# A change to a kernel

A Trainium2 kernel in raw Bass. Each change is traced through the code before it is run; then its result is given, and at the end why.

## The inputs

The reference program's inputs, by name, type and shape:

~~~text
x: float32 [1250, 1024]
src: int32 [20000]
dst: int32 [20000]
L0_gnn_W: float32 [1024, 1024]
L0_gnn_b: float32 [1024]
L0_mix_Wq: float32 [1024, 1024]
L0_mix_bq: float32 [1024]
L0_mix_Wk: float32 [1024, 1024]
L0_mix_bk: float32 [1024]
L0_mix_Wv: float32 [1024, 1024]
L0_mix_bv: float32 [1024]
L0_mix_Wo: float32 [1024, 1024]
L0_mix_bo: float32 [1024]
L0_mix_P: float32 [16, 64, 64]
L0_ffn_Wg: float32 [8, 1024, 128]
L0_ffn_Wu: float32 [8, 1024, 128]
L0_ffn_Wd: float32 [8, 128, 1024]
L0_ffn_Wr: float32 [1024, 8]
L0_ffn_temperature: float32 [1]
~~~

## The kernel

This version passes the check below. Parts that the changes do not touch are left out, as marked.

~~~python
from contextlib import ExitStack
import concourse.bass as bass
import numpy as np
from concourse import mybir
F32 = mybir.dt.float32
F32R = mybir.dt.float32r
F16 = mybir.dt.float16
I32 = mybir.dt.int32
ALU = mybir.AluOpType
ACT = mybir.ActivationFunctionType
AX_X = mybir.AxisListType.X
RMAX = bass.bass_isa.ReduceOp.max
# ... lines 13 to 15 left out
NT = (N + P - 1) // P
NP = NT * P
KC = D // P
W = D // 2
# ... lines 20 to 22 left out
NCH = (E_EDGES + 4 * P - 1) // (4 * P) * 4
# ... lines 24 to 40 left out
CHUNKS = ((0, 512), (512, 1024), (1024, 1250))
QW = (512, 512, 256)
# ... lines 43 to 58 left out
def _job_ids():
# ... lines 60 to 75 left out
    return {n: k for k, n in enumerate(names)}
JOB = _job_ids()
JOBS_DVE = {n: k for k, n in enumerate(n for n in JOB if n[0] != "q")}
# ... lines 79 to 89 left out
def gps_layer(nc, x, src, dst, wk_nat, wq_nat, pbd, bk_col, bq_col, wv_pan, bv, wh_pan, bh, wo_t, bo,
              wgu_pan, wd_pan, wr_t, temp, out):
    ctx = ExitStack()
    with ctx:
        def at(name, shape, dt, off):
            return nc.alloc_sbuf_tensor_at(name, shape, dt, offset=off)
        def sem(name):
            return ctx.enter_context(nc.semaphore(name))
# ... lines 98 to 163 left out
        mixR = [[at(f"mix{p}{j}R", [P, W], F32, off) for j, off in enumerate(mix_off[p])] for p in range(2)]
        mixL = [[at(f"mix{p}{j}L", [P, W], F32R, off) for j, off in enumerate(mix_off[p])] for p in range(2)]
# ... lines 166 to 174 left out
        cR = [at(f"cR{k}", [P, NT, P], F32, off) for k, off in enumerate(coff)]
        cL = [at(f"cL{k}", [P, NT, P], F32R, off) for k, off in enumerate(coff)]
        cH = [at(f"cH{k}", [P, NT, P], F32R, off + 5120) for k, off in enumerate(coff)]
# ... lines 178 to 193 left out
        wdH = [at(f"wd{q}H", [P, 4, W], F32R, off) for q, off in enumerate(
            (OW0, OW0 + 16384, OH, OH + 16384, OX + 20480, OW1, OW1 + 16384))]
        wdL = [at(f"wd{q}L", [P, 4, W], F32R, off) for q, off in enumerate(
            (OW0 + 8192, OW0 + 24576, OH + 8192, OH + 24576, OX + 28672, OW1 + 8192, OW1 + 24576))]
        hx_off = ((OS, OS + 8192, OS + 4096), (OS + 2048, OS + 6144, OX + 36864))
        hxH = [[at(f"hx{s}{k}H", [P, 4, P], F32R, off) for k, off in enumerate(hx_off[s])] for s in range(2)]
        hxL = [[at(f"hx{s}{k}L", [P, 4, P], F32R, off + 2048) for k, off in enumerate(hx_off[s])] for s in range(2)]
# ... lines 201 to 226 left out
        O_LOADS = ((0, 1, 0), (1, 2, 1), (2, 3, 2), (3, 4, 3), (4, 5, 12), (5, 10, 4), (10, 13, 9), (13, 14, 1),
                   (14, 15, 2), (15, 16, 3), (16, 17, 0), (17, 20, 4))
        O_LANDING = (0, 1, 2, 3, 5, 4, 5, 1, 2, 3, 0, 4)
        def ob(d):
            first, last, room = next(load for load in O_LOADS if load[0] <= d < load[1])
            room += d - first
            return ob_few[:, room, :] if room < 4 else ob_many[:, room - 4, :] if room < 12 else ob_fifth[:]
        def ob_in(d):
            n = next(n for n, load in enumerate(O_LOADS) if load[0] <= d < load[1])
# ... lines 236 to 251 left out
        MIX_MADE = ((1, 3), (3, 5), (0, 2), (2, 4))
        def down_out(d):
            return (0, d) if d < NT else (1, (d - HALF) % NT)
        ps = nc.alloc_psum_tensor("ps", [P, 8 * BANK], F32)
        def bank(b, n=BANK):
            return ps[:, b * BANK:b * BANK + n]
        def job_bank(name):
            return bank(2 + JOB[name] % 3)
# ... lines 260 to 266 left out
        in_w = [[sem(f"in_w{k}_{piece}") for piece in range(4)] for k in range(2)]
# ... lines 268 to 288 left out
        in_gu = [[sem(f"in_gu{k}_{g}") for g in range(2)] for k in range(2)]
        in_d = [sem(f"in_d{k}") for k in range(2)]
        wd_st = [sem(f"wd_st_{part}") for part in ("hi", "lo")]
# ... lines 292 to 296 left out
        ln_step = sem("ln_step")
        ln_sqrt = sem("ln_sqrt")
        xn_done = sem("xn_done")
        xn_right = sem("xn_right")
        t1_done = sem("t1_done")
        xh_done = sem("xh_done")
        xl_done = sem("xl_done")
        pan_hi = sem("pan_hi")
        pan_lo = sem("pan_lo")
        mm_done = sem("mm_done")
        ev = sem("ev")
        eq = sem("eq")
        fold_hi = sem("fold_hi")
        bias_mm = sem("bias_mm")
        bias_ev = sem("bias_ev")
        edge_step = sem("edge_step")
        range_mm = sem("range_mm")
        hot_ready = sem("hot_ready")
        hot_used = sem("hot_used")
        rest_ready = [sem(f"rest_ready{p}") for p in range(2)]
        rest_used = [sem(f"rest_used{p}") for p in range(2)]
        win_out = sem("win_out")
        acc_step = sem("acc_step")
        k_ready = sem("k_ready")
        kv_done = sem("kv_done")
        kvf = sem("kvf")
        kv_hi = sem("kv_hi")
        kv_lo = sem("kv_lo")
        deg_mm = sem("deg_mm")
# ... lines 326 to 332 stand in the diff
        h_hi = sem("h_hi")
        h_lo = sem("h_lo")
        c_own = sem("c_own")
        c_hi = sem("c_hi")
        c_lo = sem("c_lo")
        x_in = [sem(f"x_in{hf}") for hf in range(2)]
        a_done = sem("a_done")
        a_dr = sem("a_dr")
        x1s = sem("x1s")
        x2n = sem("x2n")
        t2_done = sem("t2_done")
        x2h = sem("x2h")
        x2l = sem("x2l")
        z_mm = sem("z_mm")
        z_out = sem("z_out")
        zs_mm = sem("zs_mm")
        rt = sem("rt")
        rt_act = sem("rt_act")
        wT_mm = sem("wT_mm")
        wT_out = sem("wT_out")
        gu_hi = sem("gu_hi")
        gu_lo = sem("gu_lo")
        gate_mm = sem("gate_mm")
        up_mm = sem("up_mm")
        silu_done = sem("silu_done")
        prod_step = sem("prod_step")
        wd_mix = sem("wd_mix")
        wd_hi = sem("wd_hi")
        wd_lo = sem("wd_lo")
# ... lines 362 to 379 left out
        def drained(name):
            if name[0] == "q":
                return eq, name[1] + 1
            return ev, JOBS_DVE[name] + 1
        def made(name):
            return mm_done, JOB[name] + 1
# ... lines 386 to 391 left out
        block = ctx.enter_context(nc.Block())
        @block.sync
        def _(sp):
# ... lines 395 to 400 left out
            def load_fold(f, kc):
                n = fold_index(f, kc)
                if n >= 2:
                    sp.wait_ge(*made(("fold", (n - 2) // KC, (n - 2) % KC)))
# ... lines 405 to 442 left out
            sp.wait_ge(*made(("v", 0, NT - 1)))
            load_panel(0, wv_pan[1])
            sp.wait_ge(*drained(("v", 0, NT - 1)))
# ... lines 446 to 451 left out
            sp.wait_ge(*drained(("k", 0, NT - 1)))
# ... lines 453 to 467 left out
            def load_wo(g):
                if g >= 2:
                    sp.wait_ge(*made(("m", g - 2, 1)))
# ... lines 471 to 473 left out
            def store_m(g, h):
                k = 2 * g + h
                sp.wait_ge(*drained(("m", g, h)))
                sp.dma_start(m_d[h, 0, :, M_ROWS[g], :], mH[:, k % 2, :].bitcast(F32)).then_inc(m_st[k % 2], 16)
                sp.dma_start(m_d[h, 1, :, M_ROWS[g], :], mL[:, k % 2, :].bitcast(F32)).then_inc(m_st[k % 2], 16)
            def store_mixed(n):
                k, (j, q) = n // 4, MIX_MADE[n % 4]
                sp.wait_ge(wd_hi, n + 1)
                sp.dma_start(mt_d[q - 2, 0, :, k, :], mixH[:].bitcast(F32)).then_inc(wd_st[0], 16)
                sp.wait_ge(wd_lo, n + 1)
                if n:
                    sp.wait_ge(wd_st[1], 16 * n)
                sp.dma_start(mt_d[q - 2, 1, :, k, :], mixL[k % 2][j][:].bitcast(F32)).then_inc(wd_st[1], 16)
            def store_q(j):
                m, c = j // 3, j % 3
                first, last = CHUNKS[c][0], CHUNKS[c][0] + QW[c]
                sp.wait_ge(eq, j + 1)
                if c == 2:
                    sp.wait_ge(pads, 2)
                sp.dma_start(qT_d[m, :, first:last], qF[c][:, 0:QW[c]]).then_inc(q_st[c], 16)
            for g in range(2):
                load_wo(g)
            sp.wait_ge(deg_mm, 1)
            sp.wait_ge(*drained(("k", 1, NT - 1)))
            sp.dma_start(bhb[:], bh.to_broadcast([P, D])).then_inc(in_bh, 16)
            for j in range(24):
                if 1 <= j <= KC - 2:
                    load_fold(3, j + 1)
                if j == 2:
                    sp.wait_ge(dg, 1)
                    sp.dma_start(deg_d.rearrange("(g c) -> g c", g=4), drow[:]).then_inc(deg_way, 16)
                if j == 3:
                    sp.wait_ge(deg_way, 16)
                    with nc.allow_non_contiguous_dma(reason="1280 degrees"):
                        sp.dma_start(dtmp[:, 0, :], deg_d.rearrange("(t q) -> q t", q=P)).then_inc(deg_way, 16)
                if j == 12:
                    sp.wait_ge(*made(("q", 11)))
# ... lines 511 to 519 stand in the diff
                    store_mixed(j - KC - 4)
            store_q(23)
            sp.wait_ge(*made(("q", 23)))
            load_panel(1, wh_pan[1])
            for n in range(12, 16):
                store_mixed(n)
            for p in range(2):
                sp.wait_ge(m_st[p], 32 * KC)
            def load_own(t):
                sp.dma_start(own[:, t % 4, :], c_d[t, :, t * P:(t + 1) * P]).then_inc(in_own[t % 4], 16)
            def load_mix_panel(q):
                blocks = slice(0 if q == 0 else 4, 4 if q == 0 else 8)
                for part in range(2):
                    source = mt_d[q - 2, part] if 2 <= q < 6 else m_d[q // 6, part, :, blocks, :]
                    sp.dma_start((mwH, mwL)[part][q % 2][:].bitcast(F32), source).then_inc(in_w[0][2 * (q % 2) + part], 16)
            def load_q(t):
                sp.wait_ge(*made(("h", 1, t)))
                cols = slice(t * P, (t + 1) * P)
                for k in range(2):
                    sp.dma_start(qR[k][:, :, cols], qT_d[4 * k:4 * k + 4, :, cols].rearrange("k q n -> q k n"))\
                      .then_inc(in_q[t // HALF], 16)
            for w in range(NWIN - 3, NWIN):
                sp.wait_ge(c_st[w % 3], 16 * (w // 3 + 1))
            for t in range(4):
                load_own(t)
            for n in range(NT):
                sp.wait_ge(c_own, n + 1)
                sp.dma_start(c_d[n, :, n * P:(n + 1) * P], own[:, n % 4, :]).then_inc(own_st, 16)
                if n + 4 < NT:
# ... lines 549 to 552 left out
            sp.wait_ge(*made(("h", 0, NT - 1)))
# ... lines 554 to 568 left out
            sp.wait_ge(*drained(("h", 1, NT - 1)))
            sp.wait_ge(h_lo, 2 * NT)
            sp.wait_ge(wd_st[0], 256)
            sp.wait_ge(wd_st[1], 256)
# ... lines 573 to 603 left out
            for i in range(2 * NT):
# ... lines 605 to 614 left out
                elif 13 <= i < 2 * NT - 2:
# ... lines 616 to 621 left out
            def load_wb(n):
# ... lines 623 to 625 left out
                first, last = CHUNKS[c]
                sp.dma_start(wB[n % 2][:, 0:last - first], wx_d[e:e + 1, first:last].to_broadcast([P, last - first]))\
# ... lines 628 to 631 left out
            def store_down(k, part):
                sp.wait_ge((wd_hi, wd_lo)[part], 16 + k + 1)
                sp.dma_start(wd_d[MADE[k] - 2, part], (wdH, wdL)[part][1][:].bitcast(F32)).then_inc(wd_st[part], 16)
# ... lines 635 to 637 left out
            def make_panels(n):
# ... lines 639 to 646 left out
                if n == 8:
                    store_down(1, 1)
                    sp.wait_ge(wd_st[0], 256 + 32)
# ... lines 650 to 658 left out
                if n == 14:
# ... lines 660 to 662 left out
                    sp.wait_ge(wd_st[1], 256 + 80)
# ... lines 664 to 670 left out
            def load_o(n):
                (first, last, room), (hf, t) = O_LOADS[n], down_out(O_LOADS[n][0])
                target = ob(first).unsqueeze(1) if last - first == 1 else ob_many[:, room - 4:room - 4 + last - first, :]
                source = x1_d[t:t + last - first, :, hf * W:(hf + 1) * W].rearrange("t q n -> q t n")
# ... lines 675 to 681 left out
            sp.wait_ge(wd_st[0], 256 + 80)
# ... lines 683 to 707 left out
        @block.gpsimd
        def _(pool):
# ... lines 710 to 714 left out
            def panel_lo(k, pieces=range(4)):
                for piece in pieces:
# ... lines 717 to 719 left out
                    pool.tensor_tensor(wL[k][:, kcs, :], wR[k][:, kcs, :], wH[k][:, kcs, :].bitcast(F32),
                                       ALU.subtract).then_inc(pan_lo, 1)
# ... lines 722 to 725 left out
            pool.wait_ge(consts, 7)
            pool.affine_select(out=qmask[:], in_=qmask[:], compare_op=ALU.is_ge, fill=0.0, base=0,
                               pattern=[[-WIN, 4]], channel_multiplier=1).then_inc(consts, 1)
            pool.wait_ge(consts, 8)
            pool.affine_select(out=qmask[:], in_=qmask[:], compare_op=ALU.is_ge, fill=0.0, base=WIN - 1,
                               pattern=[[WIN, 4]], channel_multiplier=-1).then_inc(consts, 1)
            for m, pattern, base, channel in ((iota[:], [[1, SRCG]], 0, 0), (iotaW[:], [[1, NWIN]], 0, 0),
                                              (rowid[:], [[P, NT]], 0, 1), (chunk[:, :, 0], [[P, 2]], -1000, 1),
                                              (chunk[:, :, 1], [[P, 2]], 1, 1)):
                pool.iota(m, pattern, base=base, channel_multiplier=channel,
                          allow_small_or_imprecise_dtypes=True).then_inc(consts, 1)
            w = 0
            for n in sorted(set(SHARE), reverse=True):
                pool.memset(share[:, w:w + SHARE.count(n)], float(n)).then_inc(consts, 1)
                w += SHARE.count(n)
            pool.wait_ge(in_bias, 32)
            wr3 = wr[:].rearrange("q (k e) -> q k e", e=NEXP)
            pool.tensor_copy(wrs[:, :, 0:NEXP], wr3).then_inc(wrs_ok, 1)
            pool.wait_ge(wrs_ok, 1)
            pool.tensor_tensor(wrs[:, :, NEXP:2 * NEXP], wr3, wrs[:, :, 0:NEXP].bitcast(F32), ALU.subtract)\
                .then_inc(wrs_ok, 1)
            split[0] += 4
            for w in range(NWIN):
                if w:
                    pool.wait_ge(acc_step, w)
                pool.wait_ge(win_out, w + 1)
                pool.tensor_tensor(acc[:], acc[:], cw[:, w % 3, :], ALU.add).then_inc(acc_step, 1)
            def wo_low(g):
# ... lines 754 to 772 stand in the diff
                pool.tensor_copy(mixH[:], mixR[k % 2][block_of][:]).then_inc(wd_hi, 1)
                pool.wait_ge(wd_hi, n + 1)
                pool.tensor_tensor(mixL[k % 2][block_of][:], mixR[k % 2][block_of][:], mixH[:].bitcast(F32), ALU.subtract)\
                    .then_inc(wd_lo, 1)
            pool.wait_ge(kv_done, 2 * NT)
            pool.memset(kvF1[:], 0.0).then_inc(pads, 1)
            pool.wait_ge(hot_used, SEEN[NWIN])
            pool.wait_ge(acc_step, NWIN)
            for w in range(NWIN - 3, NWIN):
                pool.wait_ge(c_st[w % 3], 16 * (w // 3 + 1))
            pool.memset(qF[2][:, CHUNKS[2][1] - CHUNKS[2][0]:QW[2]], 0.0).then_inc(pads, 1)
# ... lines 784 to 798 stand in the diff
            for t in range(NT):
                pool.wait_ge(in_own[t % 4], 16 * (t // 4 + 1))
                pool.tensor_tensor(own[:, t % 4, :], own[:, t % 4, :], ident[:], ALU.add).then_inc(c_own, 1)
            def add_earlier(s, d):
                g, r = d // HALF - 1, d % HALF
                pool.wait_ge(*room_in(s, d))
                pool.wait_ge(u_ok, 2 * HALF * s + (0, HALF, 0)[g] + r + 1)
                earlier = u3(s, r) if g == 1 else u2[s][:, r]
                pool.tensor_tensor(room(s, d), room(s, d), earlier, ALU.add).then_inc(o_sum, 1)
            for d in range(HALF, 2 * NT):
                add_earlier(0, d)
            def add_bias(d):
                pool.wait_ge(d_dr, d + 1)
                pool.tensor_tensor(room(0, d), room(0, d), by4(bob[:, W:D]), ALU.add).then_inc(x_in[1], 1)
            def count_low(i):
                k = C_ROOM[i]
                pool.wait_ge(c_hi, i + 1)
                pool.tensor_tensor(cL[k][:], cR[k][:], cH[k][:].bitcast(F32), ALU.subtract).then_inc(c_lo, 1)
            count_low(0)
            count_low(1)
            pool.wait_ge(in_bo, 16)
            for i in range(2 * NT):
                if i < NT:
                    add_bias(NT + i)
                if i + 2 < 2 * NT:
                    count_low(i + 2)
            def gu_low(e):
                p = e % 2
                for g in range(2):
                    pool.wait_ge(gu_hi, 2 * e + g + 1)
                    pool.tensor_tensor(guL[:, p, g], guR[:, p, g], guH[:, p, g].bitcast(F32), ALU.subtract)\
                        .then_inc(gu_lo, 1)
            def mixed_panel(k):
                first, second, target, op = ((0, 1, 1, ALU.subtract), (1, 2, 1, ALU.add), (0, 1, 0, ALU.subtract),
                                             (0, 1, 1, ALU.subtract))[k]
                if k != 2:
                    pool.wait_ge(in_d[0], 16 * (2, 3, 3, 4)[k])
                pool.tensor_tensor(wdq[target][:], wdq[first][:], wdq[second][:], op).then_inc(wd_mix, 1)
            def panel_low(k):
                source, high, low = ((0, 1, 1), (1, 1, 1), (1, 1, 1), (0, 1, 1), (1, 1, 1), (1, 0, 0), (3, 1, 1))[k]
                pool.wait_ge(wd_hi, 16 + k + 1)
# ... lines 840 to 846 stand in the diff
            pool.wait_ge(a_done, 2 * NT)
            for k in range(2):
                pool.memset(hT[k][:, :, N:NP], 0.0).then_inc(pads, 1)
            gu_low(2)
            mixed_panel(0)
            panel_low(0)
            panel_low(1)
            gu_low(3)
            mixed_panel(1)
            panel_low(2)
            mixed_panel(2)
            gu_low(4)
            panel_low(3)
            gu_low(5)
            mixed_panel(3)
            panel_low(4)
            gu_low(6)
            panel_low(5)
            panel_low(6)
            gu_low(7)
            for d in range(HALF, 2 * NT):
                add_earlier(1, d)
        @block.scalar
        def _(act):
            act.dma_start(xb[:, 0, W:D], x[0][:, W:D]).then_inc(in_x[0], 16)
            first_panel(act, 0)
            first_panel(act, 2)
            act.dma_start(xb[:, 2, :], x[2]).then_inc(in_x[2], 16)
# ... lines 875 to 892 left out
            def fold_high(f, kc):
                name = ("fold", f, kc)
                act.wait_ge(*made(name))
                act.activation(wH[(1, 1, 0, 1)[f]][:, kc, :], job_bank(name), ACT.Copy).then_inc(fold_hi, 1)
# ... lines 897 to 935 left out
            def features(hf, t):
                act.wait_ge(*drained(("k", hf, t)))
# ... lines 938 to 951 left out
            def q_feature(j):
                m, c, name = j // 3, j % 3, ("q", j)
                n = CHUNKS[c][1] - CHUNKS[c][0]
                act.wait_ge(*made(name))
# ... lines 956 to 959 left out
                act.activation(qF[c][:, 0:n], job_bank(name)[:, 0:n], ACT.Relu, scale=1.0 / HD ** 0.5,
                               bias=bqf[:, m:m + 1]).then_inc(eq, 1)
            def wo_high(g):
                act.wait_ge(in_wo[g % 2], 16 * (g // 2 + 1))
                if g >= 2:
                    act.wait_ge(*made(("m", g - 2, 1)))
                act.activation(woH[g % 2][:], woR[g % 2][:], ACT.Copy).then_inc(wo_hi, 1)
            def m_high(g, h):
                k, name = 2 * g + h, ("m", g, h)
                act.wait_ge(*made(name))
                if k >= 2:
                    act.wait_ge(m_st[k % 2], 32 * (k // 2))
                act.activation(mH[:, k % 2, :], job_bank(name), ACT.Copy).then_inc(m_hi, 1)
# ... lines 973 to 997 left out
            def h_high(hf, t):
                if (hf, t) == (0, 8):
                    act.wait_ge(wd_st[1], 256)
                act.wait_ge(*drained(("h", hf, t)))
# ... lines 1002 to 1008 left out
            def token_high(s, i):
# ... lines 1010 to 1012 left out
                elif q == 0:
                    act.wait_ge(prod_step, 24)
                elif q in (1, 4):
# ... lines 1016 to 1019 left out
                if s == 0 and i == 0:
                    act.wait_ge(own_st, 160)
                    act.wait_ge(wd_st[0], 256)
                    act.wait_ge(wd_lo, 16)
                if s == 0 and i == 1:
                    act.wait_ge(wd_st[1], 256)
# ... lines 1026 to 1089 left out
            def z_evac(k):
                first, last = ((0, 4), (4, 7), (7, 10))[k]
                act.wait_ge(z_mm, k + 1)
                if k == 0:
                    act.wait_ge(c_lo, 2 * NT)
                act.wait_ge(a_done, 2 * NT)
                act.activation(zTs[:, first * P:last * P], bank((4, 7, 4)[k])[0:2 * NEXP, 0:(last - first) * P],
                               ACT.Copy).then_inc(z_out, 1)
            z_evac(0)
            z_evac(1)
            for h in range(2):
                x2_hi(NT - 1, h)
            z_evac(2)
            for g in range(2):
                gu_high(1, g)
            def gate(n):
                c = n % 3
                cols = CHUNKS[c][1] - CHUNKS[c][0]
                act.wait_ge(gate_mm, n + 1)
                if n >= 2:
                    act.wait_ge(prod_step, 2 * (n - 2) + 2)
                act.activation(sil[:, n % 2, 0:cols], bank(PAIR[n % 4][0], cols), ACT.Silu).then_inc(silu_done, 1)
            def panel_high(k):
                source, target = ((0, 1), (1, 1), (1, 1), (0, 1), (1, 1), (1, 0), (3, 1))[k]
                if k == 0:
                    act.wait_ge(in_d[0], 32)
                elif k == 5:
                    act.wait_ge(in_d[0], 80)
# ... lines 1118 to 1124 stand in the diff
                    act.wait_ge(wd_st[0], 256 + 80)
                if k:
                    act.wait_ge(wd_lo, 16 + (k if k < 6 else 5))
                act.activation(wdH[target][:], wdq[source][:], ACT.Copy).then_inc(wd_hi, 1)
            act.wait_ge(rt, 5)
            act.activation(r_inh, r_c, ACT.Exp, scale=-1.0).then_inc(rt_act, 1)
            act.wait_ge(rt, 10)
            act.activation(r_w, r_dist, ACT.Exp, scale=-1.0 / 0.1).then_inc(rt_act, 1)
            act.activation(r_fb, r_dist, ACT.Exp, scale=-1.0 / 0.3).then_inc(rt_act, 1)
            act.wait_ge(wT_mm, 1)
            act.activation(wT[:], bank(4)[0:NT * NEXP, 0:P], ACT.Copy).then_inc(wT_out, 1)
            gate(0)
            for n in range(24):
                e, c = n // 3, n % 3
                if n + 1 < 24:
                    gate(n + 1)
                if c == 2 and e + 2 < NEXP:
                    for g in range(2):
                        gu_high(e + 2, g)
                if n in (3, 4, 7, 9, 12, 15, 16):
                    panel_high((3, 4, 7, 9, 12, 15, 16).index(n))
                if n in (20, 21):
                    token_high(1, n - 20)
            for i in range(2, 7 * HALF):
                token_high(1, i)
                if 3 <= i < 3 + HALF:
                    first_product_out(1, i - 3)
        @block.vector
        def _(dve):
# ... lines 1154 to 1158 left out
            def refine(value, y, t, out_y, step, s):
# ... lines 1160 to 1163 left out
                dve.tensor_scalar(t, t, -0.5, 1.5, ALU.mult, ALU.add).then_inc(step, 1)
# ... lines 1165 to 1167 left out
            def refine_row(value, y, t, out_y, step, s):
                dve.tensor_scalar(t, y, y, value, ALU.mult, ALU.mult).then_inc(step, 1)
                dve.wait_ge(step, s + 1)
                dve.tensor_scalar(t, t, -0.5, 1.5, ALU.mult, ALU.add).then_inc(step, 1)
# ... lines 1172 to 1174 left out
            def ln1_stats(t):
# ... lines 1176 to 1182 left out
                dve.tensor_scalar(st[:, 14:15], st[:, 13:14], EPS, None, ALU.add).then_inc(ln_step, 1)
# ... lines 1184 to 1193 left out
            def x_low(t, halves=range(2)):
                for h in halves:
                    dve.wait_ge(xh_done, 2 * t + h + 1)
                    cols = (slice(None), slice(4 * h, 4 * h + 4), slice(t * P, (t + 1) * P))
                    dve.tensor_tensor(xnL[cols], t1_bank(t, h).rearrange("q (k n) -> q k n", k=4),
                                      xnH[cols].bitcast(F32), ALU.subtract).then_inc(xl_done, 1)
            def v_out(hf, t):
                name = ("v", hf, t)
                dve.wait_ge(*made(name))
# ... lines 1203 to 1206 left out
                dve.tensor_tensor(vst[:, t, :], job_bank(name), bvb[:], ALU.add).then_inc(ev, 1)
            def k_out(hf, t):
                name = ("k", hf, t)
                dve.wait_ge(*made(name))
# ... lines 1211 to 1214 left out
                dve.tensor_tensor(ktmp[:, t % 2, :], job_bank(name), kbb[:], ALU.add).then_inc(ev, 1)
            def fold_low(f, kc):
                name, w = ("fold", f, kc), (1, 1, 0, 1)[f]
                dve.wait_ge(fold_hi, fold_index(f, kc) + 1)
                dve.tensor_tensor(wL[w][:, kc, :], job_bank(name), wH[w][:, kc, :].bitcast(F32), ALU.subtract)\
                   .then_inc(ev, 1)
            def edges_convert():
# ... lines 1222 to 1226 left out
                edge(dve.tensor_tensor(dmin[:], dmin[:], d5F[:], ALU.add))
                assert es[0] == EDGE_MIN
            def edges_keys():
# ... lines 1230 to 1234 left out
                for g in (2, 3):
                    edge(dve.scalar_tensor_tensor(out=srcG[:], in0=srcF[:], scalar=float(g * SRCG), in1=srcG[:],
                                                  op0=ALU.is_ge, op1=ALU.add))
                edge(dve.scalar_tensor_tensor(out=key2[:, 0:NCH], in0=srcG[:], scalar=-float(SRCG), in1=srcF[:],
                                              op0=ALU.mult, op1=ALU.add))
                edge(dve.scalar_tensor_tensor(out=key1[:, 0:NCH], in0=srcG[:], scalar=float(WIN), in1=d31F[:],
                                              op0=ALU.mult, op1=ALU.add))
                edge(dve.scalar_tensor_tensor(out=key1[:, 0:NCH], in0=d5F[:], scalar=512.0, in1=key1[:, 0:NCH],
                                              op0=ALU.mult, op1=ALU.add))
# ... lines 1244 to 1259 left out
            def edges_row():
                dve.wait_ge(range_mm, 3)
                edge(dve.tensor_scalar(row4[:, 0, :], bank(5)[0:1, 0:NWIN], 1000.0, float(NCH - 1), ALU.add, ALU.min))
                edge(dve.tensor_tensor(row4[:, 2, :], row4[:, 0, :], share[:], ALU.add))
                edge(dve.scalar_tensor_tensor(out=row4[:, 1, :], in0=row4[:, 2, :], scalar=1.0,
                                              in1=bank(5)[0:1, NWIN:2 * NWIN], op0=ALU.add, op1=ALU.max))
# ... lines 1266 to 1272 left out
            dve.tensor_scalar(xn[:, 0, W:D], xb[:, 0, W:D], lnw[:, 0, 18:19], lnw[:, 0, 19:20], ALU.mult, ALU.add)\
# ... lines 1274 to 1302 left out
            def hot_pair(target1, target2, w, column, ready):
                dve.tensor_scalar(target1, iota[:, 0:P], key1[:, column], -512.0 * w, ALU.subtract, ALU.is_equal)
                dve.tensor_scalar(target2, iota[:], key2[:, column], None, ALU.is_equal).then_inc(ready, 1)
            def one_hots(w, begin, end):
                dve.load(span, rng[0:1, w, :])
                first = dve.snap(span[0], min_val=0, max_val=NCH - 1)
                stop = dve.snap(span[1], min_val=2, max_val=NCHX - 1)
                closes = end == SEEN[w + 1]
                def counted(n):
                    if n >= RING:
                        dve.wait_ge(hot_used, n - RING + 1)
                    hot_pair(hot1[:, n % RING, :], hot2[:, n % RING, :], w, bass.ds(first + (n - SEEN[w]), 1), hot_ready)
# ... lines 1315 to 1319 left out
                with dve.Fori(first + SHARE[w], stop) as j:
# ... lines 1321 to 1323 left out
                    dve.reg_add(rests[p], rests[p], 1)
                counted(end - 1)
            def kv_out(hf):
                target = (kvF0, kvF1)[hf]
                dve.wait_ge(kv_done, (hf + 1) * NT)
                if hf:
                    dve.wait_ge(pads, 1)
                for k in range(2):
                    own = slice(k * HD, (k + 1) * HD)
                    dve.tensor_copy(target[own, :, own], bank(5, 4 * HD).rearrange("q (g m) -> q g m", g=4)[own, :, :])\
                       .then_inc(kvf, 1)
            for s in range(NT, 4 * NT):
                t = s % NT
                if s == NT + 1:
                    dve.wait_ge(xn_done, NT)
                    dve.wait_ge(t1_done, 2 * NT)
                for portion in PORTIONS.get(s, ()):
                    one_hots(*portion)
                if NT + 4 <= s < NT + 8:
                    kcs = slice(2 * (t - 4), 2 * (t - 4) + 2)
                    dve.wait_ge(pan_hi, t + 1)
                    dve.tensor_tensor(wL[0][:, kcs, :], wR[0][:, kcs, :], wH[0][:, kcs, :].bitcast(F32), ALU.subtract)\
                       .then_inc(pan_lo, 1)
                if s // NT % 2:
                    k_out(s // NT // 2, t)
                else:
                    if t == 0:
                        kv_out(0)
# ... lines 1352 to 1366 stand in the diff
            for j in range(24):
                if j < KC:
                    fold_low(3, j)
                else:
                    m_low((j - KC) // 2, (j - KC) % 2)
                if j == 0:
                    for hf in range(2):
                        own = slice(4 * hf, 4 * hf + 4)
                        dve.wait_ge(kv_hi, hf + 1)
                        dve.tensor_tensor(kvL[:, own, :], (kvF0, kvF1)[hf][:], kvH[:, own, :].bitcast(F32), ALU.subtract)\
                           .then_inc(kv_lo, 1)
                if j == 1:
                    dve.wait_ge(deg_mm, 1)
                    dve.tensor_scalar(drow[:], bank(6)[0:4, 0:SRCG], 1.0, None, ALU.add).then_inc(dg, 1)
                if j == 5:
                    dve.wait_ge(deg_way, 32)
                    dve.tensor_reduce(degi[:, 0:1], dtmp[:, 0, :], AX_X, ALU.max).then_inc(dg_max, 1)
                if j == 8:
                    dve.wait_ge(dg_sqrt, 1)
                    dve.reciprocal(dtmp[:, 2, :], dtmp[:, 1, :]).then_inc(dg, 1)
                    dve.wait_ge(dg, 2)
                    refine(dtmp[:, 0, :], dtmp[:, 2, :], dtmp[:, 3, :], dis[:], dg, 2)
                    dve.wait_ge(dg_max, 2)
                    dve.tensor_scalar(flag[:], degi[:, 1:2], float(EXACT_COUNT), None, ALU.is_gt).then_inc(dg_max, 1)
            def h_out(hf, t):
                name, k = ("h", hf, t), hf * NT + t
                dve.wait_ge(*made(name))
                if k >= 2:
                    dve.wait_ge(h_hi, k - 1)
                dve.tensor_tensor(htmp[:, t % 2, :], job_bank(name), bhb[:, hf * W:(hf + 1) * W], ALU.add)\
                   .then_inc(ev, 1)
            def h_low(hf, t):
                dve.wait_ge(h_hi, hf * NT + t + 1)
                if (hf, t) == (0, 0):
                    dve.wait_ge(wd_st[1], 192)
                if (hf, t) == (0, 4):
                    dve.wait_ge(wd_st[0], 256)
                    dve.wait_ge(wd_lo, 16)
                if (hf, t) == (0, 7):
                    dve.wait_ge(wd_st[1], 256)
# ... lines 1407 to 1412 left out
                dve.scalar_tensor_tensor(out=low, in0=source, scalar=dis[:, t:t + 1], in1=high.bitcast(F32),
                                         op0=ALU.mult, op1=ALU.subtract).then_inc(h_lo, 1)
            def token_low(s, i):
                dve.wait_ge(hx_hi, 7 * HALF * s + i + 1)
                dve.tensor_tensor(hxL[s][i % 3][:], hx_source(s, i), hxH[s][i % 3][:].bitcast(F32), ALU.subtract)\
                   .then_inc(hx_lo, 1)
            def first_sums(s, r):
                if s == 0:
                    dve.wait_ge(in_q[1], 32 * HALF)
                dve.tensor_tensor(hs1[s][:, r], tokens(s, 0, r + HALF), tokens(s, 1, r + HALF), ALU.add).then_inc(hs, 1)
                dve.wait_ge(hs, 4 * HALF * s + 2 * r + 1)
                dve.tensor_tensor(hs2[s][:, r], hs1[s][:, r], tokens(s, 0, r), ALU.subtract).then_inc(hs, 1)
            def third_sum(s, r):
                dve.tensor_tensor(tokens(s, 0, r + HALF), tokens(s, 0, r), tokens(s, 0, r + HALF), ALU.subtract).then_inc(hs, 1)
            def fourth_sum(s, r):
                dve.tensor_tensor(tokens(s, 1, r), tokens(s, 1, r), hs2[s][:, r], ALU.subtract).then_inc(hs, 1)
            def result(s, d, group):
# ... lines 1430 to 1433 left out
                dve.tensor_tensor(room(s, d), by4(down_bank(group, d % HALF)), room(s, d), ALU.add).then_inc(d_dr, 1)
            def product_out(s, j):
# ... lines 1436 to 1441 left out
                elif q == 2:
                    dve.wait_ge(p1_out, HALF * s + r + 1)
                    dve.tensor_tensor(u2[s][:, r], by4(down_bank(1, r)), u2[s][:, r], ALU.add).then_inc(u_ok, 1)
                elif q == 3:
                    dve.wait_ge(u_ok, 2 * HALF * s + r + 1)
                    dve.tensor_tensor(u3(s, r), by4(down_bank(2, r)), u2[s][:, r], ALU.add).then_inc(u_ok, 1)
# ... lines 1448 to 1474 left out
            def add_bias(t):
                dve.wait_ge(in_bo, 16)
                dve.wait_ge(d_dr, t + 1)
                dve.tensor_tensor(x1_rows(0, t), x1_rows(0, t), by4(bob[:, 0:W]), ALU.add).then_inc(x_in[0], 1)
            def add_sums(i):
# ... lines 1480 to 1482 left out
                dve.scalar_tensor_tensor(out=x1_rows(hf, t), in0=by4(bank(5 + i % 2)), scalar=dis[:, t:t + 1],
                                         in1=x1_rows(hf, t), op0=ALU.mult, op1=ALU.add).then_inc(a_dr, 1)
# ... lines 1485 to 1488 left out
            def ln2(t):
# ... lines 1490 to 1493 left out
                dve.tensor_scalar(st[:, 14:15], st[:, 13:14], EPS, None, ALU.add).then_inc(x1s, 1)
# ... lines 1495 to 1501 left out
            def x2_low(t):
                for h in range(2):
# ... lines 1504 to 1509 left out
                    dve.tensor_tensor(low, by4(bank(2 * (t % 2) + h)), high.bitcast(F32),
                                      ALU.subtract).then_inc(x2l, 1)
# ... lines 1512 to 1537 left out
            route(dve.tensor_tensor(by_tile(zlog[:]), by_tile(zlog[:]), sums[:, :, 1, :], ALU.add))
# ... lines 1539 to 1541 left out
            route(dve.tensor_scalar(r_inh, r_inh, 1.0, None, ALU.add))
            route(dve.reciprocal(r_inh, r_inh))
            route(dve.tensor_scalar(r_dist, r_inh, CENTER, None, ALU.subtract))
            route(dve.tensor_scalar(r_c, r_inh, -1.0, CENTER, ALU.mult, ALU.add))
# ... lines 1546 to 1551 left out
            route(dve.tensor_reduce(r_s, by_tile(r_w), AX_X, ALU.add))
# ... lines 1553 to 1557 left out
            for k in range(2):
# ... lines 1559 to 1563 left out
                if k == 0:
                    route(dve.tensor_copy(r_mask, r_eq))
                    route(dve.scalar_tensor_tensor(out=r_c, in0=r_eq, scalar=-2.0, in1=r_c, op0=ALU.mult,
                                                   op1=ALU.add))
            route(dve.tensor_tensor(r_mask, r_mask, r_eq, ALU.add))
            route(dve.tensor_tensor(r_fb, r_fb, r_mask, ALU.mult))
            def normalise(m):
                route(dve.tensor_reduce(r_s, by_tile(m), AX_X, ALU.add))
# ... lines 1572 to 1576 left out
            route(dve.tensor_scalar(r_none, r_none, -1.0, 1.0, ALU.mult, ALU.add))
            route(dve.tensor_tensor(by_tile(r_w), by_tile(r_w), spread(r_none), ALU.mult))
            route(dve.tensor_tensor(r_w, r_w, r_fb, ALU.add))
# ... lines 1580 to 1582 left out
            def product(n):
# ... lines 1584 to 1593 left out
                first, last = CHUNKS[c]
                dve.tensor_tensor(hT[n // 12][:, n // 3 % 4, first:last], prd[:, n % 2, 0:cols], sil[:, n % 2, 0:cols],
# ... lines 1596 to 1603 left out
        @block.tensor
        def _(pe):
# ... lines 1606 to 1619 left out
            def free_bank(name):
                if JOB[name] >= 3:
                    pe.wait_ge(*drained(JOB_NAMES[JOB[name] - 3]))
            def rows(name, t, w, ready=None):
                free_bank(name)
                target, cols = job_bank(name), slice(t * P, (t + 1) * P)
# ... lines 1626 to 1634 left out
            def fold(f, kc):
# ... lines 1636 to 1638 left out
                for g in range(4):
                    mm = pe.matmul(job_bank(name)[:, g * P:(g + 1) * P], foldin[:, n % 2, g, :],
# ... lines 1641 to 1650 left out
            def chunk_windows():
                pe.wait_ge(edge_step, EDGE_MIN)
                for a, m in enumerate((d5F, dmin)):
# ... lines 1654 to 1670 left out
            def products(t, terms, kcs):
                target, cols = job_bank(("v", 0, t)), slice(t * P, (t + 1) * P)
# ... lines 1673 to 1719 left out
            def window(w, begin, end):
# ... lines 1721 to 1734 left out
                first = pe.snap(span[0], min_val=0, max_val=NCH - 1)
                stop = pe.snap(span[1], min_val=2, max_val=NCHX - 1)
                with pe.Fori(first + SHARE[w], stop):
# ... lines 1738 to 1756 left out
            for s in range(NT, 4 * NT):
                t, hf = s % NT, s // NT // 2
                if s // NT % 2:
                    if t == 0:
                        pe.wait_ge(*drained(("fold", hf, KC - 1)))
# ... lines 1762 to 1773 left out
            def columns(name, m, c, w):
                free_bank(name)
                first, last = CHUNKS[c]
                target, block_cols = job_bank(name)[:, 0:last - first], slice(m % 4 * P, (m % 4 + 1) * P)
                for kc in range(KC):
                    pe.matmul(target, wH[w][:, kc, block_cols], xnH[:, kc, first:last], start=(kc == 0), stop=False)
                    pe.matmul(target, wH[w][:, kc, block_cols], xnL[:, kc, first:last], start=False, stop=False)
                    mm = pe.matmul(target, wL[w][:, kc, block_cols], xnH[:, kc, first:last], start=False,
                                   stop=(kc == KC - 1))
                mm.then_inc(mm_done, 1)
            def mixed(g, h):
# ... lines 1785 to 1789 left out
                pe.matmul(job_bank(name), kvH[:, M_ROWS[g], :], woH[g % 2][:, cols], start=True, stop=False)
                pe.matmul(job_bank(name), kvH[:, M_ROWS[g], :], woL[g % 2][:, cols], start=False, stop=False)
                pe.matmul(job_bank(name), kvL[:, M_ROWS[g], :], woH[g % 2][:, cols], start=False, stop=True)\
# ... lines 1793 to 1796 left out
            for j in range(24):
                m, c = j // 3, j % 3
                if j == 0:
                    pe.wait_ge(*drained(("fold", 2, KC - 1)))
                if j == 12:
                    pe.wait_ge(*drained(("fold", 3, KC - 1)))
# ... lines 1803 to 1813 left out
            def bank_is_free(s, q, r):
# ... lines 1815 to 1817 left out
                elif q == 4:
                    pe.wait_ge(u_ok, sums + HALF + r + 1)
                elif q == 6:
                    pe.wait_ge(d_dr, results + 2 * HALF + r + 1)
                elif n < 8 and s == 0:
                    if n >= 4:
                        pe.wait_ge(*drained(("h", 1, NT - 1)))
                elif n < 8:
                    pe.wait_ge(silu_done, 21 + n // 2)
                    pe.wait_ge(prod_step, 2 * (20 + n // 2) + 1)
                elif n - 8 < HALF:
                    pe.wait_ge(d_dr, results + n - 8 + 1)
                elif n - 8 < 2 * HALF:
# ... lines 1831 to 1833 left out
            def seven_products(s, q, r):
# ... lines 1835 to 1839 left out
                elif r == 0 and q < 2:
                    pe.wait_ge(wd_lo, 16 + 6 + q)
                elif r == 0:
# ... lines 1843 to 1877 left out
                for h in range(2):
                    pe.wait_ge(x2n, 2 * t + h + 1)
                    if t >= 2:
                        pe.wait_ge(x2l, 2 * (t - 2) + h + 1)
                    for k in range(4):
                        kc = 4 * h + k
                        mm = pe.transpose(bank(2 * (t % 2) + h)[:, k * P:(k + 1) * P], xz[h][t % 2][:, k * P:(k + 1) * P], ident[:])
                    mm.then_inc(t2_done, 1)
            def router(k):
                first, last = ((0, 4), (4, 7), (7, 10))[k]
                cols, n = slice(first * P, last * P), (last - first) * P
                target = bank((4, 7, 4)[k])
                pe.wait_ge(x2l, 2 * last)
                if k == 0:
                    pe.wait_ge(wrs_ok, 2)
                if k == 2:
                    pe.wait_ge(z_out, 1)
                for kc in range(KC):
                    pe.matmul(target[0:2 * NEXP, 0:n], wrs[:, kc, :], x2H(kc)[:, cols], start=(kc == 0), stop=False)
                    mm = pe.matmul(target[0:NEXP, 0:n], wrs[:, kc, 0:NEXP], x2L(kc)[:, cols], start=False,
                                   stop=(kc == KC - 1))
                mm.then_inc(z_mm, 1)
            def logits(k):
                first, last = ((0, 4), (4, 7), (7, 10))[k]
                pe.wait_ge(z_out, 2 if k == 0 else k + 1)
                for t in range(first, last):
                    mm = pe.transpose(bank(7)[:, 2 * t * NEXP:2 * (t + 1) * NEXP], zTs[:, t * P:(t + 1) * P],
                                      ident[0:2 * NEXP, 0:2 * NEXP])
# ... lines 1906 to 1912 stand in the diff
            for i in range(2 * NT):
                aggregate(i)
                if i >= NT + 2:
                    x2_transposes(i - NT - 2)
            x2_transposes(NT - 2)
            def expert(n, g):
                e, c = n // 3, n % 3
                p, (first, last) = e % 2, CHUNKS[c]
                target = bank(PAIR[n % 4][g], last - first)
                if c == 0:
                    pe.wait_ge(gu_lo, 2 * e + g + 1)
                if n >= 4 and g == 0:
                    pe.wait_ge(silu_done, n - 3)
                    pe.wait_ge(prod_step, 2 * (n - 4) + 1)
                for kc in range(KC):
                    high, low = guH[:, p, g, kc, :], guL[:, p, g, kc, :]
                    pe.matmul(target, high, x2H(kc)[:, first:last], start=(kc == 0), stop=False)
                    pe.matmul(target, high, x2L(kc)[:, first:last], start=False, stop=False)
                    mm = pe.matmul(target, low, x2H(kc)[:, first:last], start=False, stop=(kc == KC - 1))
                mm.then_inc((gate_mm, up_mm)[g], 1)
            router(0)
            router(1)
            pe.wait_ge(a_dr, 2 * NT)
            x2_transposes(NT - 1)
            pe.wait_ge(x2l, 2 * (NT - 1))
            expert(0, 0)
            logits(0)
            router(2)
# ... lines 1941 to 1978 left out
def kernel(**inputs):
# ... lines 1980 to 1984 left out
    for k, a in enumerate(_layouts(np, **{name: np.asarray(a) for name, a in inputs.items()})):
# ... lines 1986 to 1992 left out
~~~

## The check

Each version is built for the chip and then run in the instruction-level simulator with its race detector on. The run must end, and the outputs must be finite and agree with the reference within bounds. A version can fail by a data race, a semaphore race, a deadlock, NaN or inf, wrong values, a read of memory that it has not written, or a refusal by the build. The simulator fills memory that was never written with NaN and refuses most reads of bytes that still belong to an earlier tile.

## Change 1, to the kernel above

~~~diff
--- before.py
+++ after.py
@@ -326,7 +326,7 @@
         dg = sem("dg")
         dg_sqrt = sem("dg_sqrt")
         dg_max = sem("dg_max")
-        m_raw = sem("m_raw")
+        mix_sums = sem("mix_sums")
         wo_hi = sem("wo_hi")
         wo_lo = sem("wo_lo")
         m_hi = sem("m_hi")
@@ -511,9 +511,9 @@
                     load_panel(0, wh_pan[0])
                 if j >= KC:
                     g, h = (j - KC) // 2, (j - KC) % 2
-                    store_m(g, h)
                     if h == 1 and g + 2 < KC:
                         load_wo(g + 2)
+                    store_m(g, h)
                 if j >= 1:
                     store_q(j - 1)
                 if j >= KC + 4:
@@ -754,19 +754,9 @@
                 pool.wait_ge(wo_hi, g + 1)
                 pool.tensor_tensor(woL[g % 2][:], woR[g % 2][:], woH[g % 2][:].bitcast(F32), ALU.subtract)\
                     .then_inc(wo_lo, 1)
-            def mixed_sums(k):
-                rooms = mixR[k % 2]
-                pool.wait_ge(m_raw, 4 * k + 4)
-                for n, (first, second, target, op) in enumerate(((3, 1, 1, ALU.subtract), (1, 0, 0, ALU.add),
-                                                                 (3, 0, 3, ALU.subtract), (2, 0, 2, ALU.subtract))):
-                    if n in (1, 2):
-                        pool.wait_ge(wd_mix, 4 * k + n)
-                    pool.tensor_tensor(rooms[target][:], rooms[first][:], rooms[second][:], op).then_inc(wd_mix, 1)
             def mixed_blocks(n):
                 k, block_of = n // 4, MIX_MADE[n % 4][0]
-                if n % 4 == 0:
-                    mixed_sums(k)
-                pool.wait_ge(wd_mix, 4 * k + 4)
+                pool.wait_ge(mix_sums, 7 * k + 7)
                 if n:
                     pool.wait_ge(wd_lo, n)
                     pool.wait_ge(wd_st[0], 16 * n)
@@ -784,15 +774,15 @@
             for j in range(24):
                 if j < 2:
                     wo_low(j)
-                if j >= KC + 2 and (j - KC) % 2 == 0 and (j - KC) // 2 + 1 < KC:
-                    wo_low((j - KC) // 2 + 1)
                 if j == 6:
                     pool.wait_ge(dg_max, 1)
                     pool.partition_all_reduce(degi[:, 1:2], degi[:, 0:1], P, RMAX).then_inc(dg_max, 1)
+                if j >= KC + 4:
+                    mixed_blocks(j - KC - 4)
+                if j >= KC + 2 and (j - KC) % 2 == 0 and (j - KC) // 2 + 1 < KC:
+                    wo_low((j - KC) // 2 + 1)
                 if j in (15, 17, 19, 21):
                     panel_lo(0, ((j - 15) // 2,))
-                if j >= KC + 4:
-                    mixed_blocks(j - KC - 4)
             for n in range(12, 16):
                 mixed_blocks(n)
             panel_lo(1)
@@ -840,7 +830,7 @@
                 if 1 <= k < 5:
                     pool.wait_ge(wd_st[1], 256 + 16 * k)
                 if k:
-                    pool.wait_ge(wd_mix, 16 + (0, 1, 2, 3, 4, 4, 4)[k])
+                    pool.wait_ge(wd_mix, (0, 1, 2, 3, 4, 4, 4)[k])
                 pool.tensor_tensor(wdL[low][:], wdq[source][:], wdH[high][:].bitcast(F32), ALU.subtract).then_inc(wd_lo, 1)
             for e in range(2):
                 gu_low(e)
@@ -1118,7 +1108,7 @@
                 elif k == 6:
                     act.wait_ge(in_d[1], 16)
                 else:
-                    act.wait_ge(wd_mix, 16 + k)
+                    act.wait_ge(wd_mix, k)
                 if k in (1, 3, 4):
                     act.wait_ge(wd_st[0], 256 + 16 * k)
                 if k == 6:
@@ -1352,15 +1342,33 @@
                     v_out(1, t)
                 if s >= 2 * NT and 1 <= t <= KC:
                     fold_low(s // NT - 1, t - 1)
+            def mix_block(k):
+                round_of, place, ps_of = k // 4, k % 4, job_bank(("m", k // 2, k % 2))
+                rooms, n = mixR[round_of % 2], 7 * round_of
+                if place == 0:
+                    if round_of >= 2:
+                        dve.wait_ge(wd_st[1], 16 * (4 * (round_of - 2) + 3))
+                    dve.tensor_copy(rooms[0][:], ps_of).then_inc(mix_sums, 1)
+                elif place == 1:
+                    dve.tensor_copy(rooms[1][:], ps_of).then_inc(mix_sums, 1)
+                    dve.wait_ge(mix_sums, n + 1)
+                    dve.tensor_tensor(rooms[3][:], ps_of, rooms[0][:], ALU.subtract).then_inc(mix_sums, 1)
+                elif place == 2:
+                    if round_of >= 2:
+                        dve.wait_ge(wd_st[1], 16 * (4 * (round_of - 2) + 4))
+                    dve.wait_ge(mix_sums, n + 3)
+                    dve.tensor_tensor(rooms[2][:], ps_of, rooms[3][:], ALU.add).then_inc(mix_sums, 1)
+                else:
+                    dve.wait_ge(mix_sums, n + 4)
+                    dve.tensor_tensor(rooms[1][:], ps_of, rooms[1][:], ALU.subtract).then_inc(mix_sums, 1)
+                    dve.tensor_tensor(rooms[0][:], ps_of, rooms[3][:], ALU.subtract).then_inc(mix_sums, 1)
+                    dve.tensor_tensor(rooms[2][:], rooms[2][:], ps_of, ALU.subtract).then_inc(mix_sums, 1)
             def m_low(g, h):
                 k, name = 2 * g + h, ("m", g, h)
                 dve.wait_ge(m_hi, k + 1)
+                mix_block(k)
                 if k >= 2:
                     dve.wait_ge(m_st[k % 2], 32 * (k // 2))
-                if k >= 8:
-                    entry = [block for block, _ in MIX_MADE].index(k % 4)
-                    dve.wait_ge(wd_st[1], 16 * (k // 4 * 4 - 8 + entry + 1))
-                dve.tensor_copy(mixR[k // 4 % 2][k % 4][:], job_bank(name)).then_inc(m_raw, 1)
                 dve.tensor_tensor(mL[:, k % 2, :], job_bank(name), mH[:, k % 2, :].bitcast(F32), ALU.subtract)\
                    .then_inc(ev, 1)
             kv_out(1)
@@ -1906,7 +1914,6 @@
                 mm.then_inc(zs_mm, 1)
             pe.wait_ge(dg_max, 3)
             big = pe.value_load(flag[0:1, 0:1], min_val=0, max_val=1)
-            pe.wait_ge(*drained(("h", 1, NT - 1)))
             for q in range(7):
                 for r in range(HALF):
                     seven_products(0, q, r)
~~~

### Trace

1. Hunks in order.
- Semaphore `m_raw` becomes `mix_sums`.
- SP: `load_wo(g + 2)` now precedes `store_m(g, h)`.
- Pool: `mixed_sums` is gone, and `mixed_blocks` waits `mix_sums` at `7 * k + 7`.
- Pool loop: `mixed_blocks` now comes before `wo_low` and `panel_lo`.
- `wd_mix` waits lose their base of 16 in Pool `panel_low` and ACT `panel_high`.
- DVE: `mix_block(k)` computes the sums from the PSUM job bank into `mixR`. It runs before the `m_st` wait.
- PE: the wait on the last h job before `seven_products(0, ...)` is gone.

2. Algebra. Call the four blocks of a round M0..M3. The old code gave r1 = M3-M1, r0 = M3-M1+M0, r3 = M3-r0 = M1-M0, r2 = M2-r0 = M2-M3+M1-M0. The new code gives:
- place 0: r0 = M0.
- place 1: r1 = M1, r3 = M1-M0.
- place 2: r2 = M2+M1-M0.
- place 3: r1 = M3-M1, r0 = M3-(M1-M0), r2 = M2+M1-M0-M3.

All four match. Round and place follow from k = 2g+h, and `("m", k // 2, k % 2)` is the same job as `name`.

3. Counts and same-engine hazards. The increments are 1, 2, 1, 3, so the sums after each place are n+1, n+3, n+4, n+7. The Trainium skill says DVE read-after-write needs a semaphore.
- r3 reads r0 after `n + 1`.
- r2 reads r3 after `n + 3`.
- Place 3 waits `n + 4`, which covers r1 (n+2), r3 and the first r2. Its three operations write r1, r0, r2, and none reads another's output.
- The overwrite of r0 follows its reader, the r3 operation, counted at n+3.

Pool's targets are 7, 14, 21, 28 for rounds 0..3, and the total is 28.

4. Operand legality. Each new DVE operation has one PSUM input and one SBUF input at most, with fp32 output to SBUF. The skill's limit of one PSUM tensor input holds. All are full 128-partition operands.

5. PSUM sharing. ACT reads the job bank in `m_high`. DVE waits `m_hi` at k+1 before `mix_block(k)`, so the two reads do not collide. PE reuses the bank after `drained`, counted by the `ev` on the `mL` operation, which is issued last on the strict-FIFO DVE. The reads in `mix_block` stand before it.

6. Is a room overwritten while its low part is still being stored? `MIX_MADE` takes rooms 1, 3, 0, 2 as entries 0..3.
- k=8 writes r0 and waits `wd_st[1]` at 48, which is entries 0, 1, 2.
- k=9 writes r1 and r3, already covered by 48.
- k=10 writes r2 and waits 64.
- k=12 waits 16*7 = 112, and k=14 waits 128.

SP issues each low store only after `wd_st[1]` has reached 16*n, so these counts name exact stores. A low store follows `wd_lo`, so Pool has also finished reading the room. Closed.

7. First use of the rooms. Room 3 of round 0 is now written at k=1 instead of k=3, and that of round 1 at k=5 instead of k=7, without the older `m_st` wait in front. What held those bytes before rests on `mix_off` and the left-out lines 98 to 163. Rooms 0 and 1 of each round were already written early. This stays open, with no printed conflict.

8. SP order. `load_wo(g+2)` waits `made(("m", g, 1))`. That PE job consumed `woH` and `woL` of g, so ACT and Pool have read `woR[g%2]`. `store_m` touches `mH` and `mL` only, so nothing in the load needed it. The wait can be met without `store_m(g,1)`. The body lines 471 to 473 are left out.

9. Does the Pool reorder deadlock? `KC` is 8.
- At j=12 `mixed_blocks(0)` needs `mix_sums` 7, thus k=3 (g=1), whose `wo_low(1)` ran at j=1. Then `wo_low(3)` runs.
- At j=13 `mixed_blocks(1)` needs `wd_st[0]` 16, from SP j=12 after `store_m(2,0)`. That needs `wo_low(2)`, done at j=10.
- At j=14 `mixed_blocks(2)` needs SP j=13, thus k=5, still g=2. Then `wo_low(4)` runs.
- At j=15 it needs k=6 from SP j=14, g=3, done at j=12.
- At j=16 it needs `mix_sums` 14 and `store_mixed(3)`, both k=7. Then `wo_low(5)` runs.
- At j=18 it needs SP j=17, k=9, g=4, done at j=14.
- At j=20 it needs k=11, g=5, done at j=16. Then `wo_low(7)` runs.
- At j=23 it needs SP j=22, k=14, g=7, done at j=20.

In general Pool j requires k = j-9, whose g panel was made at an earlier j. DVE at k=8 waits store 2 (SP j=14), and DVE k=12 waits store 6 (SP j=18), both behind it. `panel_lo` at 15 to 21 is merely later; it feeds the h jobs. No cycle appears.

10. `wd_mix` now comes only from `mixed_panel`, four increments. In `panel_low` the targets are 1, 2, 3, 4, 4, 4, and `mixed_panel(0)`, (1), (2), (3) precede panel_low 0, 2, 3, 4 on Pool.
- `panel_low(1)` needs 1, `panel_low(2)` needs 2, `panel_low(3)` needs 3 and `panel_low(4)` needs 4: each is present.
- ACT k=1..4 waits k, the former 16+k less 16.

`store_mixed` counts `wd_hi` and `wd_lo`, which still reach 16 from `mixed_blocks`, so their base stays. No printed wait on `wd_mix` above 4 or on `m_raw` remains; some lines of `make_panels` are left out.

11. The removed PE wait. `seven_products(0, q, r)` writes PSUM, and h jobs sit in banks 2, 3, 4 through `job_bank`. `bank_is_free` for n<8, s=0 waits `drained(("h", 1, NT - 1))` when n >= 4. The question is whether n=0..3 land in banks 2 to 4. The bank table and `PAIR` are left out. Evidence: the s=1 branch waits on `silu_done` at 21 + n//2, so n=0..3 use `PAIR[0]` and `PAIR[1]`. `expert(0, 0)` waits x2l for tile NT-2, which occupied banks 0 and 1, so `PAIR[0]` likely holds these. If `PAIR[1]` is banks 5 and 6, the split at n=4 is exact.

12. Are banks 5 and 6 free of older readers then? `kv_out(1)` and the degree read of bank 6 are on DVE before the m jobs finish. PE has waited for later `ev` values in `free_bank` for the h jobs, so those are ordered. The SBUF operands of the products carry their own waits on hx and panel loads. DVE and ACT issue their own token work from the third token on after their h work. PE no longer needs the wait for anything else printed.

13. Weighing. The sums, counts, waits and queue orders close. The riskiest new access is the first four products on PSUM beside the last h evacuation. It is closed by `if n >= 4:` with its drained wait, provided the first four banks avoid 2 to 4. The earlier write of room 3 is second. If either fails, a data race is the expected form. The forecast is a pass.

Verdict before the run: it passes the check (chance of passing: 80 in 100).

### Result

The version passed the check.

## Why change 1 passed

A near version failed with a data race:

~~~text
PsumBankConflict: PSUM bank conflict (core 0): Activation READ(ps) and the earlier DVE READ(ps) both use PSUM bank 2, partitions 0-31, and nothing orders them: the earlier instruction is DVE instruction #666 and engine Activation is only synchronized with DVE instructions through #664.
Prior Instruction I-6267 : DVE TensorCopy wait:S[mm_done]>=82 out=[dt.float32@mix00R_132_set:[[512, 128], [1, 512]]] in=[dt.float32@ps_set+1024:[[4096, 128], [1, 512]]]  update:S[mix_sums]++1
[cut]
~~~

From that version to this one:

~~~diff
--- before.py
+++ after.py
@@ -1366,7 +1366,6 @@
             def m_low(g, h):
                 k, name = 2 * g + h, ("m", g, h)
-                dve.wait_ge(*made(name))
+                dve.wait_ge(m_hi, k + 1)
                 mix_block(k)
-                dve.wait_ge(m_hi, k + 1)
                 if k >= 2:
                     dve.wait_ge(m_st[k % 2], 32 * (k // 2))
~~~

The place most easily broken is the PSUM read in `mix_block(k)`. It reads the same job bank that `m_high` reads on ACT, and a wait on PE's `mm_done` alone would release both engines at once.

In `m_low`, `dve.wait_ge(m_hi, k + 1)` stands before `mix_block(k)`, so every DVE read of the bank follows ACT's copy. The `ev` increment comes last, on the `mL` subtraction, so PE reuses the bank only after all the reads.

The near version waited `made(name)` first and `m_hi` only after `mix_block(k)`. Its message shows exactly that DVE read: a TensorCopy into `mix00R`, waiting `mm_done` at 82, from `ps` offset 1024. That is bank 2, and job index 81 gives 2 + 81 % 3 = 2. The ACT instruction is cut off, but it is likely the `m_high` copy of the same job. Nothing ordered the two reads.

The deciding rule comes from the message and the PSUM skill page: two engines may not be in one bank and quadrant at once, reads against reads included. The page has this collision raise an error on trn2 and return wrong data. The near version was not run on a chip.

The trace in hindsight. The forecast was right. Step 5 decided it: it named the `m_hi` wait before `mix_block`, the order the near version reverses. The increments 1, 2, 1, 3 do total 7 per round and 28 over four rounds, and the store waits 48, 64, 112 and 128 recount.

Step 13 ranked the first four products as riskiest, while the near failure sat at step 5's place. Steps 7, 11 and 12 rested on left-out lines: `mix_off`, the bank table and `PAIR`, with `PAIR[1]` a guess. Steps 8 and 10 also noted unseen bodies. The pass settles for the simulator that the earlier room writes and the removed PE wait race with nothing. It settles nothing about the chip.

To carry over. When a change adds reads of a PSUM bank on a second engine, check that they are ordered with the first engine's reads of that bank, as here by the wait on `m_hi` before the first new read; a wait on the matmul whose result both engines read does not by itself order the two readers.
